# A change to a kernel

A Trainium2 kernel in raw Bass. Each change is traced through the code before it is run; then its result is given, and at the end why.

## The inputs

The reference program's inputs, by name, type and shape:

~~~text
x: float32 [4, 128, 64, 64]
L0_conv_g_w: float32 [64, 128]
L0_conv_g_b: float32 [64]
L0_conv_theta_w: float32 [64, 128]
L0_conv_theta_b: float32 [64]
L0_conv_phi_w: float32 [64, 128]
L0_conv_phi_b: float32 [64]
L0_conv_W_w: float32 [128, 64]
L0_conv_W_b: float32 [128]
L1_conv_Wq: float32 [128, 128]
L1_conv_bq: float32 [128]
L1_conv_Wk: float32 [128, 128]
L1_conv_bk: float32 [128]
L1_conv_Wv: float32 [128, 128]
L1_conv_bv: float32 [128]
~~~

## The kernel

This version passes the check below. Parts that the changes do not touch are left out, as marked.

~~~python
from contextlib import ExitStack
import concourse.bass as bass
from concourse import mybir
ALU = mybir.AluOpType
ACT = mybir.ActivationFunctionType
AX = mybir.AxisListType
F32 = mybir.dt.float32
F32R = mybir.dt.float32r
P = 128
QB = 512
KT = 128
TPG = 2
GC = TPG * QB
SUB = QB // P
P_BUFS = 8
SHARP_BUFS = 6
SLOTS_0 = (2, 3, 4, 5, 0, 1, 6, 7)
SHARED_BUFS = 2
HI_SLOTS = (2, 3, 0, 1)
LAG = 3
BATCH = 2
BATCH_AT = 1
PIECES_AT = [[3 if s in three else 2 if s < 14 else 0 for s in range(16)]
             for three in ((6, 8, 10, 12), (7, 8, 10, 12))]
PAIRS_AT = (((5, 11), (0, 3, 5, 7, 9, 11, 13), (1, 3, 5, 7, 9, 11, 13)),
            ((), tuple(range(14)), (12, 13)))
BEHIND_FIRST = (("g", 0), ("phi", 2), ("phi", 3), ("g", 1), ("phi", 4), ("phi", 5), ("g", 2), ("g", 3),
                ("phi", 6), ("phi", 7), ("g", 4), ("g", 5), ("g", 6), ("g", 7), ("busy", 1), ("busy", 2))
MOVED = (0, 1, 2, 14, 15)
SEED_0 = 0
SENT_0 = (4, 8, 12)
ADDED_0 = (1, 2, 3, 5, 6, 7, 9, 10, 11, 13, 14, 15)
TAKE_AT = 3
FOLD_AT = {None: (None, None), 0: (1, 1), 1: (3, 2)}
DEN_AT = 5
RDEN_AT, RDEN_AT_PAIRS = 8, 9
OUT_AT, OUT_AT_PAIRS = 10, 11
FINISH_AT = (11, 9)
PHI_AT, G_AT = (11, 9), (13, 12)
OPEN_PHI_AT, OPEN_G_AT = 2, 4
K_AT, V_AT = 11, 11
MOVES_AT = ({6: 0, 8: 1, 10: 2, 12: 3, 14: 4}, {1: 5, 3: 6, 5: 7})
NEXT_Q_AT, NEXT_Q_AT_PAIRS = 14, 15
DIAG_AT = 14
ROW_AT = 15
K_LO_AT = 12
V_LO_AT = 13
WHOLE_CHUNK = 1
WHOLE = (2, 3)
HALVED = tuple(s for s in range(16) if s not in WHOLE)
SEEDS = 2
SEED_AT = {2: 0, 3: 2}
SENT = tuple(range(4, 16))
class Stage:
    def __init__(self, t, layer, b, keys, prev=None, prev_nth=None, prev_b=None, prepares=None, made=None,
                 made_keys=None, prepared_before=None, nxt=None, opening=False, late_values=False):
        self.t, self.layer, self.b, self.keys = t, layer, b, keys
        self.prev, self.prev_nth, self.prev_b = prev, prev_nth, prev_b
        self.prepares, self.made, self.made_keys = prepares, made, made_keys
        self.prepared_before, self.nxt = prepared_before, nxt
        self.opening, self.late_values = opening, late_values
class Step:
    def __init__(self, stage, i, i_known, blocks):
        self.stage, self.layer, self.b, self.i, self.i_known = stage, stage.layer, stage.b, i, i_known
        self.parity = i_known % 2
        self.g = stage.t * blocks + i
        self.nth = self.b * blocks + i
        self.opens = i_known == 0
        self.prev = stage.prev if self.opens else self.layer
        self.prev_nth = stage.prev_nth if self.opens else self.nth - 1
        self.prev_b = stage.prev_b if self.opens else self.b
        self.prev_i = blocks - 1 if self.opens else i - 1
        last = i_known == blocks - 1
        self.nxt = self.layer if not last else stage.nxt[0] if stage.nxt else None
        self.nxt_b = self.b if not last else stage.nxt[1] if stage.nxt else None
        self.nxt_keys = stage.keys if not last else stage.nxt[2] if stage.nxt else None
        self.new_keys = last
        self.ends = self.nxt is None
        self.by_pair = self.nxt == 0
        self.moved = MOVED if self.layer == 0 and self.by_pair and self.prev != 1 else ()
        self.groups_before = 2 * blocks * (i_known + (blocks if stage.late_values else 0))
        self.next_q = None
        if i_known < blocks - 2:
            self.next_q = (self.layer, self.b, i + 2)
        elif stage.nxt:
            self.next_q = (stage.nxt[0], stage.nxt[1], i_known + 2 - blocks)
CONST_PARTS = (("wt_theta", P), ("wt_phi", P), ("wt_g", P // 2), ("vec", 8), ("g_bias", 2),
               ("wt_out", P), ("wt_q", P), ("wk", P), ("wt_v", P), ("idt", P))
FIRST_CONSTS = 5
def build(nc, x, consts, out):
    B, C, N = x.shape
    IC = P // 2
    assert C == P and 2 * IC == P and N % (2 * QB) == 0
    BLOCKS = N // QB
    TILES = N // KT
    GROUPS = TILES // TPG
    PIECES = SUB * BLOCKS
    PAIRS = PIECES // 2
    HALF = QB // 2
# ... lines 100 to 102 left out
    ADDS = len(ADDED_0)
    assert sorted((SEED_0,) + SENT_0 + ADDED_0) == list(range(GROUPS))
    TPC = QB // KT
    SCALES = (1.0, float(C) ** -0.5)
    X_PARTS = 4
    pieces = [(t, c) for c in range(BLOCKS) for t in range(SUB)]
    pairs = [(t, c) for c in range(BLOCKS // 2) for t in range(SUB)]
    with ExitStack() as ctx:
        def sb(name, shape, dt=F32):
            return ctx.enter_context(nc.sbuf_tensor(name, shape, dt))
        def sem(name):
            return ctx.enter_context(nc.semaphore(name))
        mid = nc.dram_tensor("mid", [B, C, N], F32, kind="Internal").ap()
        scores = ctx.enter_context(nc.psum_tensor("scores", [P, 2, GC], F32))
        rough = ctx.enter_context(nc.psum_tensor("rough", [P, GC], F32))
        acc_out = ctx.enter_context(nc.psum_tensor("acc_out", [P, 2, QB], F32))
# ... lines 119 to 163 left out
        TH_B, PHI_B, OUT_B, Q_B, K_B, V_B, K_S = (vec[:, i:i + 1] for i in range(7))
        def first_image(c):
            return probs[:, 0:4].rearrange("p a (h c) -> p (a h) c", c=QB)[:, c]
# ... lines 167 to 217 left out
        def cols(t, i, n=QB):
            return t[:, bass.ds(i * n, n)] if not isinstance(i, int) else t[:, i * n:(i + 1) * n]
        def image(t, b):
            return t[b] if isinstance(b, int) else t[bass.ds(b, 1)].rearrange("a c n -> (a c) n")
        def settle(eng):
            eng.sem_inc(s_settled[eng], 1)
        def held(c):
            return cols((g_vals, hold)[c // 4], c % 4)
        def rd(ap):
            return ap.bitcast(F32)
        def run_stage(eng, stage, block):
            def step(i, i_known):
                block(Step(stage, i, i_known, BLOCKS))
            for i in range(BLOCKS):
                step(i, i)
        def run_all(eng, block):
            last = BLOCKS - 1
            run_stage(eng, Stage(0, 0, 0, keys=0, prepares="phi", made=1, made_keys=1, nxt=(0, 1, 1), opening=True), block)
            run_stage(eng, Stage(1, 0, 1, keys=1, prev=0, prev_nth=last, prev_b=0, prepares="kv", made=0,
                                 made_keys=0, prepared_before="phi", nxt=(1, 0, 0)), block)
            for b in range(B - 2):
                run_stage(eng, Stage(2 * b + 2, 1, b, keys=0, prev=0, prev_nth=(b + 1) * BLOCKS + last, prev_b=b + 1,
                                     prepares="phi", made=b + 2, made_keys=1, prepared_before="kv",
                                     nxt=(0, b + 2, 1)), block)
                run_stage(eng, Stage(2 * b + 3, 0, b + 2, keys=1, prev=1, prev_nth=b * BLOCKS + last,
                                     prev_b=b, prepares="kv", made=b + 1, made_keys=0, prepared_before="phi",
                                     nxt=(1, b + 1, 0)), block)
            run_stage(eng, Stage(2 * B - 2, 1, B - 2, keys=0, prev=0, prev_nth=(B - 1) * BLOCKS + last, prev_b=B - 1,
                                 prepares="late", made=B - 1, made_keys=1, prepared_before="kv",
                                 nxt=(1, B - 1, 1)), block)
            run_stage(eng, Stage(2 * B - 1, 1, B - 1, keys=1, prev=1, prev_nth=(B - 2) * BLOCKS + last, prev_b=B - 2,
                                 late_values=True), block)
        def slot(st, s):
            return (st.groups_before + s) % SHARP_BUFS if st.layer else SLOTS_0[s % P_BUFS]
        def hi_part(s):
            return p_hi[:, HI_SLOTS[s % len(HI_SLOTS)]]
        def used(g, s):
            return g * GROUPS + s + 1 + P_BUFS
        def added(nth, s):
            return nth * ADDS + max(ADDED_0.index(s), 1) + P_BUFS
        def joined(nth):
            return nth * ADDS + ADDS + P_BUFS
        def sent_0(nth, s):
            return 16 * (nth * len(SENT_0) + SENT_0.index(s) + 1)
        def summed_0(eng, nth, s):
            if s == SEED_0:
                eng.wait_ge(s_copied, 16 * nth + 16)
            elif s in SENT_0:
                eng.wait_ge(s_sent_0, sent_0(nth, s))
            else:
                eng.wait_ge(s_plus, added(nth, s))
        def seeded(nth, s):
            return nth * SEEDS + s // 2 + 1
        def sent(nth, s):
            return 16 * (nth * len(SENT) // TPG + (s - SENT[0]) // TPG + 1)
        def v_lows(b, c):
            return b * (BLOCKS - 1) + v_chunk(c) + 1
        def v_chunk(c):
            return c - (c > WHOLE_CHUNK)
        def whole_of(g, s):
            return g * GROUPS + s + 3
        def summed(eng, nth, s):
            if s < 2 * SEEDS:
                eng.wait_ge(s_seed, seeded(nth, s))
            else:
                eng.wait_ge(s_sent[s % TPG], sent(nth, s))
# ... lines 284 to 309 left out
        def moves(g):
            t, i = divmod(g, BLOCKS)
            return layer_of(t) == 0 and not (t >= 3 and i == 0) and not (t >= 1 and i == BLOCKS - 1)
        def moved_until(g, s):
            return len(MOVED) * sum(moves(n) for n in range(g)) + MOVED.index(s) + 1
        def shifted(nth, s):
            return nth * GROUPS + s + 1
# ... lines 317 to 342 left out
        def halved(nth, s):
            return nth * len(HALVED) + HALVED.index(s) + 1
        def rden_at(st):
            return RDEN_AT_PAIRS if st.layer == 0 and st.by_pair and st.prev == 0 else RDEN_AT
        def before(st):
            return st.prev, st.g - 1, st.prev_nth, 1 - st.parity
        def two_banks(m):
            return cols(rough, m % 2)
        rough_pair = rough[:].rearrange("p (h c) -> p h c", c=QB)
        pair_banks = (rough_pair, acc_out[:])
        def half(h):
            return slice(h * IC, (h + 1) * IC)
        def tiles_of_half(src, h):
            return src.rearrange("p (a h k) -> p a h k", h=TPG, k=KT)[:, :, h]
        def layer_of(t):
            return 0 if t < 2 else 1 if t == 2 * B - 1 else 1 - t % 2
        def rough_until(g):
            return sum((PAIRS, PIECES)[layer_of(n // BLOCKS)] for n in range(g + 1))
        block = ctx.enter_context(nc.Block())
        @block.sync
        def _(sp):
# ... lines 364 to 369 left out
            def load_q(g, layer, b, i):
                sp.wait_ge(p_q, g)
                if layer == 1:
                    sp.wait_ge(s_mid, (b * BLOCKS + i) * 16 + 48)
                settle(sp)
                sp.dma_start(x_q[:], cols(image((x, mid)[layer], b), i)).then_inc(s_xq, 16)
            def load_residual(g, layer, b, i):
                sp.wait_ge(s_done, g + 2)
                settle(sp)
                sp.dma_start(x_res[:], cols(image((x, mid)[layer], b), i)).then_inc(s_xres, 16)
            def store_mid(b, i):
                settle(sp)
                sp.dma_start(cols(image(mid, b), i), mid_new[:]).then_inc(s_mid, 16)
            def store_out(b, i):
                settle(sp)
                sp.dma_start(cols(image(out, b), i), result[:]).then_inc(s_stored, 16)
            def load_kv(st, layer, c):
                if layer == 1:
                    sp.wait_ge(s_mid, (st.stage.made * BLOCKS + c) * 16 + 48)
                settle(sp)
                sp.dma_start(x_kv[:], cols(image((x, mid)[layer], st.stage.made), c)).then_inc(s_xkv, 16)
            def phi_read(chunks):
                sp.wait_ge(p_phi, chunks)
                sp.wait_ge(p_g, chunks)
            def kv_read(chunks):
                sp.wait_ge(h_k, chunks)
                sp.wait_ge(p_v, chunks)
            def load_prep(st):
                kind, made = st.stage.prepares, st.stage.made
                if kind is None:
                    return
                if st.stage.opening:
# ... lines 402 to 415 left out
            def copy_probs(st):
                sp.wait_ge(s_whole, whole_of(st.g, SEED_0))
                if st.prev == 0:
                    sp.wait_ge(s_plus, joined(st.prev_nth))
                elif st.prev == 1:
                    sp.wait_ge(s_fold, st.g)
                settle(sp)
                sp.dma_start(sent_sums[:, 0], probs[:, slot(st, SEED_0)]).then_inc(s_copied, 16)
            def block_program(st):
# ... lines 425 to 427 left out
                if st.layer == 0:
                    copy_probs(st)
                if st.prev is not None:
                    sp.wait_ge(s_done, st.g + 2)
                    if st.prev == 1:
# ... lines 433 to 446 left out
        def _(pe):
            mm = nc.tensor.matmul
            def project(place, w, src, done):
                mm(place, w, src, start=True, stop=True).then_inc(done, 1)
            def project_halves(place, src):
                for h in range(TPG):
                    last = mm(place[half(h), 0:HALF].rearrange("p (a k) -> p a k", k=KT), wt_phi[:, half(h)],
                              tiles_of_half(src, h), start=True, stop=True)
                last.then_inc(p_phi, 1)
            def project_keys(place, w, src, done):
                width = w.shape[1]
                for k in range(TPC):
                    last = mm(place[:, k * width:(k + 1) * width], src[:, k * KT:(k + 1) * KT], w,
                              start=True, stop=True)
                last.then_inc(done, 1)
            def next_queries(g, layer, place):
                pe.wait_ge(s_xq, 16 * g)
                project(place, (wt_theta, wt_q)[layer], x_q[:], p_q)
            def rough_piece(keys, parity, piece, place):
                t, c = piece
                mm(place, qry_a[:, parity, t * P:(t + 1) * P], cols(keys, c), start=True, stop=True).then_inc(s_rough, 1)
            def rough_of_pair(keys, parity, pair, places):
                t, c = pair
                for h in range(TPG):
                    last = mm(places[:, h], qry_a[half(h), parity, t * P:(t + 1) * P], cols(keys, c)[half(h)],
                              start=True, stop=True)
                last.then_inc(s_rough, 1)
            def shift_row(g, parity):
                pe.wait_ge(s_diag, g + 1)
                pe.wait_ge(s_done, g + 1)
                mm(acc_out[:, parity], ones_r[:], diag[:, parity], start=True, stop=True).then_inc(s_row, 1)
            def score_group(st, s, between=None):
                if st.layer == 1 and s >= 2:
                    pe.wait_ge(s_shifted, shifted(st.nth, s - 2))
                elif s < 2 and st.prev == 1:
                    pe.wait_ge(s_shifted, shifted(st.prev_nth, GROUPS + s - 2))
                elif s - 2 in st.moved:
                    pe.wait_ge(s_moved, moved_until(st.g, s - 2))
                elif s < 2 and st.prev == 0 and moves(st.g - 1) and GROUPS + s - 2 in MOVED:
                    pe.wait_ge(s_moved, moved_until(st.g - 1, GROUPS + s - 2))
                else:
                    pe.wait_ge(s_whole, whole_of(st.g, s - 2))
                hi, lo = keys_a[st.stage.keys], keys_b[st.stage.keys]
                g, parity = st.g, st.parity
                qa, qb = qry_a[:, parity], qry_b[:, parity]
                if st.layer == 0:
                    k = slice(s * KT, (s + 1) * KT)
                    products = [(hi[:, k], qa), (lo[:, k], qa), (hi[:, k], qb)]
                    if s not in st.moved:
                        products.append((share[:], shift_rows[:, parity]))
                    for n, (keys, qry) in enumerate(products):
                        if s == 0 and n == 2:
                            pe.wait_ge(l_q, g + 1)
                        if n == 3 and between is not None:
                            between()
                        if s == 0 and n == 3:
                            pe.wait_ge(s_row_sb, g + 1)
                        for h in range(TPG):
                            last = mm(scores[:, s % 2, h * QB:(h + 1) * QB], keys[half(h)], qry[half(h)],
                                      start=n == 0, stop=n == len(products) - 1)
                    last.then_inc(s_scores, 1)
                    return
                for h in range(TPG):
                    k = slice((s * TPG + h) * KT, (s * TPG + h + 1) * KT)
                    place = scores[:, s % 2, h * QB:(h + 1) * QB]
                    if h == 1 and between is not None:
                        between()
                    mm(place, hi[:, k], qa, start=True, stop=False)
                    mm(place, lo[:, k], qa, start=False, stop=False)
                    if s == 0 and h == 0:
                        pe.wait_ge(l_q, g + 1)
                    last = mm(place, hi[:, k], qb, start=False, stop=True)
                last.then_inc(s_scores, 1)
            def halved_values(b, first_block, g, nth, parity, s):
                if s == 0:
                    pe.wait_ge(s_done, g + 1)
                    pe.wait_ge(s_row_sb, g + 1)
                if first_block:
                    pe.wait_ge(l_v, v_lows(b, s // TPG))
                pe.wait_ge(s_p_lo, halved(nth, s))
                for h in range(TPG):
                    k = slice((s % TPG * TPG + h) * KT, (s % TPG * TPG + h + 1) * KT)
                    hi, lo = v_hi[:, v_chunk(s // TPG), k], v_lo[:, v_chunk(s // TPG), k]
                    at = slice(h * QB, (h + 1) * QB)
                    tile = s * TPG + h
                    mm(acc_out[:, parity], hi, hi_part(s)[:, at], start=tile == 0, stop=False)
                    mm(acc_out[:, parity], hi, p_lo[:, s % len(HI_SLOTS), at], start=False, stop=False)
                    last = mm(acc_out[:, parity], lo, hi_part(s)[:, at], start=False, stop=tile == TILES - 1)
                last.then_inc(s_used, 1)
            def value_batch(vals, g, parity, first):
                if first == 0:
                    pe.wait_ge(s_done, g + 1)
                    pe.wait_ge(s_row_sb, g + 1)
                for s in range(first, first + BATCH):
                    pe.wait_ge(s_whole, whole_of(g, s))
                    for h in range(TPG):
                        p = probs[:, SLOTS_0[s % P_BUFS], h * QB:(h + 1) * QB]
                        last = mm(acc_out[h * IC:(h + 1) * IC, parity], cols(vals, s * TPG + h, IC), p,
                                  start=s == 0, stop=s == GROUPS - 1)
                    last.then_inc(s_used, 1)
            def value_group(st, s):
                pe.wait_ge(s_whole, whole_of(st.g, s))
                for h in range(TPG):
                    p = probs[:, slot(st, s), h * QB:(h + 1) * QB]
                    last = mm(acc_out[:, st.parity], cols(v_vals, s % TPG * TPG + h, KT), p,
                              start=False, stop=False)
                last.then_inc(s_used, 1)
            def values(st, s):
                if s < LAG and st.prev == 1:
                    halved_values(st.prev_b, False, st.g - 1, st.prev_nth, 1 - st.parity, GROUPS + s - LAG)
                if s == BATCH_AT and st.prev == 0:
                    first = st.stage.opening or (st.opens and st.layer == 0)
                    value_batch(g_first if first else g_vals, st.g - 1, 1 - st.parity, GROUPS - BATCH)
                if s >= LAG and st.layer == 1 and s - LAG in WHOLE:
                    if st.opens:
                        pe.wait_ge(h_v, st.b * BLOCKS + WHOLE_CHUNK + 1)
                    value_group(st, s - LAG)
                elif s >= LAG and st.layer == 1:
                    halved_values(st.b, st.opens, st.g, st.nth, st.parity, s - LAG)
                if s > BATCH and s % BATCH == BATCH_AT and st.layer == 0:
                    value_batch(g_first if st.stage.opening else g_vals, st.g, st.parity, s - BATCH - BATCH_AT)
            def denominators(g, parity):
                pe.wait_ge(s_y, g + 1)
                pe.wait_ge(s_fold, g + 1)
                for t in range(SUB):
                    last = mm(acc_out[:, parity, 2 * t:2 * t + 2], total[:, t * P:(t + 1) * P], ones[:, 0:2],
                              start=True, stop=True)
                last.then_inc(s_den, 1)
            def reciprocal_rows(g, parity):
                pe.wait_ge(s_rdiag, 2 * g + 2)
                mm(acc_out[:, parity], ones_r[:], rdiag[:, 0], start=True, stop=False)
                mm(acc_out[:, parity], ones_r[:], rdiag[:, 1], start=False, stop=True).then_inc(s_rden, 1)
            def out_projection(g, parity):
                pe.wait_ge(s_norm, g + 1)
                mm(acc_out[:, parity], wt_out, o_sb[:], start=True, stop=True).then_inc(s_wy, 1)
            def small_products():
                pe.wait_ge(s_late_const, 16)
                mm(rough[:, QB:QB + 2], wk, ones[:, 0:2], start=True, stop=True)
                mm(rough[:, QB + 2:QB + 4], wt_out, g_bias, start=True, stop=True).then_inc(s_small, 1)
            def busy(n):
                for _ in range(n):
                    mm(scores[:, 0, 0:QB], ones[:], total[:], start=True, stop=True)
            def first_phi(c):
                if c >= 2:
                    pe.wait_ge(h_phi, c - 1)
                if c % 2 == 0:
                    pe.wait_ge(s_x0[c // 2], 16)
                project_halves(scores[:, c % 2, 0:QB], first_image(c))
            def first_g(c):
                if c >= 2:
                    pe.wait_ge(h_g, c - 1)
                project_keys(scores[:, c % 2, QB:GC], wt_phi_g, first_image(c), p_g)
            def first_pair(m):
                t, c = pairs[m]
                if m == 0:
                    pe.wait_ge(l_q, 1)
                if t == 0:
                    pe.wait_ge(h_phi, 2 * c + 2)
                if m >= 2:
                    pe.wait_ge(s_reduced, m)
                rough_of_pair(keys_a[0], 0, pairs[m], pair_banks[m % 2])
# ... lines 608 to 633 left out
            def block_program(st):
                at = PIECES_AT[st.layer] if st.nxt == 1 else [0] * GROUPS
                mid, before_values, behind_values = PAIRS_AT[st.layer] if st.by_pair else ((), (), ())
                free_bank = acc_out[:, 1 - st.parity]
                stage = st.stage
                m = 0
                def piece():
                    nonlocal m
                    t, c = pieces[m]
                    if m == 0:
                        pe.wait_ge(h_q, st.g + 2)
                    if m == 1:
                        pe.wait_ge(l_q, st.g + 2)
                    if t == 0 and st.new_keys:
                        pe.wait_ge(s_k_hi, st.nxt_b * BLOCKS + c + 1)
                    pe.wait_ge(s_reduced, rough_until(st.g) + max(m, 1))
                    rough_piece(keys_a[st.nxt_keys], 1 - st.parity, pieces[m], two_banks(m))
                    m += 1
                def pair():
                    nonlocal m
                    t, c = pairs[m]
                    if m == 0:
                        pe.wait_ge(h_q, st.g + 2)
                        pe.wait_ge(l_q, st.g + 2)
                        if st.prev is None:
                            pe.wait_ge(s_diag, st.g + 1)
                    if t == 0 and st.new_keys:
                        pe.wait_ge(h_phi, st.nxt_b * BLOCKS + 2 * c + 2)
                    pe.wait_ge(s_reduced, rough_until(st.g) + m + 1)
                    rough_of_pair(keys_a[st.nxt_keys], 1 - st.parity, pairs[m], rough_pair)
                    m += 1
                def project_phi(c, n):
                    pe.wait_ge(s_xkv, 16 * n + 16)
                    pe.wait_ge(s_done, st.g + 2)
                    project_halves(free_bank, x_kv[:])
                def project_g(c):
                    pe.wait_ge(h_phi, stage.made * BLOCKS + c + 1)
                    project_keys(free_bank, wt_g, x_kv[:], p_g)
                for s in range(GROUPS):
                    if s == 0 and st.opens and st.layer == 0 and st.prev is not None:
                        pe.wait_ge(h_g, (st.b + 1) * BLOCKS)
                        pe.wait_ge(l_phi, (st.b + 1) * BLOCKS + 1)
                    if s == 0 and st.opens and st.layer == 1:
                        pe.wait_ge(l_k, (st.b + 1) * BLOCKS + 1)
                    pieces_first = st.layer == 0 and st.nxt == 1 and s > 0 and s % BATCH != BATCH_AT
                    if pieces_first:
                        for _ in range(min(at[s], 2)):
                            piece()
                    score_group(st, s, pair if s in mid else piece if st.layer == 1 and at[s] == 3 and st.nxt == 1 else None)
                    if st.nxt == 1 and not pieces_first:
                        for _ in range(min(at[s], 2)):
                            piece()
                    if st.layer == 1 and s in before_values:
                        pair()
                    if st.by_pair and st.layer == 0 and s == NEXT_Q_AT_PAIRS and st.next_q:
                        pe.wait_ge(s_reduced, rough_until(st.g + 1) + 1)
                        next_queries(st.g + 2, st.next_q[0], two_banks(1))
                    if s == ROW_AT and st.nxt is not None:
                        if stage.prepares == "kv":
                            pe.wait_ge(h_v, stage.made * BLOCKS + st.i + 1)
                            if st.i != WHOLE_CHUNK:
                                pe.wait_ge(l_v, v_lows(stage.made, st.i))
                        if stage.opening and st.i_known < BLOCKS - 1:
                            pe.wait_ge(h_g, BLOCKS + st.i + 2)
                        if stage.prepares == "phi" and not stage.opening:
                            pe.wait_ge(h_g, stage.made * BLOCKS + st.i + 1)
                        if stage.prepares == "late":
                            pe.wait_ge(h_hold, st.i + 1)
                        shift_row(st.g + 1, 1 - st.parity)
                    if st.prev is not None:
                        layer, g, nth, parity = before(st)
                        if s == DEN_AT:
                            denominators(g, parity)
                        if layer == 0 and s == (OUT_AT_PAIRS if st.layer == 0 and st.by_pair else OUT_AT):
                            out_projection(g, parity)
                    if st.layer == 0 and s in before_values:
                        pair()
                    values(st, s)
                    if s == rden_at(st) and st.prev is not None:
                        reciprocal_rows(st.g - 1, 1 - st.parity)
                    if st.layer == 0 and at[s] == 3:
                        piece()
                    if stage.opening and st.opens:
                        if s == OPEN_PHI_AT:
                            project_phi(0, 0)
                        if s == OPEN_G_AT:
                            project_g(0)
                    if stage.prepares == "phi" and not (stage.opening and st.new_keys):
                        c, n = (st.i + 1, st.i + 1) if stage.opening else (st.i, st.g)
                        if s == PHI_AT[st.prev or 0]:
                            project_phi(c, n)
                        if s == G_AT[st.prev or 0]:
                            project_g(c)
                    if s == V_AT and stage.prepares in ("kv", "late"):
                        pe.wait_ge(s_xkv, 16 * st.g + 16)
                        pe.wait_ge(s_done, st.g + 2)
                        project_keys(free_bank, wt_v, x_kv[:], p_v)
                    if s in behind_values:
                        pair()
                    if s == NEXT_Q_AT and st.next_q and not (st.by_pair and st.layer == 0):
                        pe.wait_ge(s_reduced, rough_until(st.g + 1) + 1)
                        next_queries(st.g + 2, st.next_q[0], two_banks(1))
                if st.ends:
                    for s in range(GROUPS - LAG, GROUPS):
                        halved_values(st.b, False, st.g, st.nth, st.parity, s)
                    denominators(st.g, st.parity)
                    reciprocal_rows(st.g, st.parity)
            run_all(pe, block_program)
        @block.scalar
        def _(act):
            def copy(dst, src, bias=None, scale=1.0):
                if bias is None:
                    return nc.scalar.activation(dst, src, ACT.Copy)
                return nc.scalar.activation(dst, src, ACT.Identity, bias=bias, scale=scale)
            def scaled(dst, src, scale):
                return nc.scalar.activation(dst, src, ACT.Copy, scale=scale)
            def take_q_hi(g, layer, parity, src):
                act.wait_ge(p_q, g + 1)
                copy(qry_a[:, parity], src, (TH_B, Q_B)[layer]).then_inc(h_q, 1)
            def take_phi(n, keys, c, src, buf):
                act.wait_ge(p_phi, n + 1)
                copy(buf[:, 0:HALF], src[:, 0:HALF], PHI_B)
                copy(cols(keys_a[keys], c, HALF), src[:, 0:HALF], PHI_B).then_inc(h_phi, 1)
            def take_g(n, vals, c, src):
                act.wait_ge(p_g, n + 1)
                copy(cols(vals, c, TPC * IC), src[:, 0:TPC * IC]).then_inc(h_g, 1)
            def make_k(n, keys, c, src):
                act.wait_ge(l_k, n + 1)
                copy(cols(keys_a[keys], c), src, K_B, K_S).then_inc(s_k_hi, 1)
                copy(whole[:], src, K_B, K_S).then_inc(h_k, 1)
            def take_v(n, c, src):
                act.wait_ge(p_v, n + 1)
                copy(v_vals[:] if c == WHOLE_CHUNK else v_hi[:, v_chunk(c)], src).then_inc(h_v, 1)
            def hold_v(n, c, src):
                act.wait_ge(p_v, n + 1)
                copy(held(c), src).then_inc(h_hold, 1)
            def move_v(g, c):
                act.wait_ge(s_used, used(g, TPG * c + 1))
                act.wait_ge(h_hold, c + 1)
                copy(v_vals[:] if c == WHOLE_CHUNK else v_hi[:, v_chunk(c)], held(c)).then_inc(h_v, 1)
            def shift_to_row(g, parity):
                act.wait_ge(s_row, g + 1)
                copy(shift_rows[:, parity], acc_out[:, parity]).then_inc(s_row_sb, 1)
            def reciprocal_diag(g, part):
                act.wait_ge(s_rparts, 2 * g + part + 1)
                for t in range(SUB):
                    last = scaled(rdiag[:, part, t * P:(t + 1) * P], idt, rd(rparts[:, part, t:t + 1]))
                last.then_inc(s_rdiag, 1)
            def take_output(g, parity):
                act.wait_ge(s_used, (g + 1) * GROUPS + P_BUFS)
                act.wait_ge(s_done, g + 2)
                copy(o_sb[:], acc_out[:, parity]).then_inc(s_y, 1)
            def probs_shifted(st, s):
                act.wait_ge(s_shifted, shifted(st.nth, s))
                place = probs[:, slot(st, s)]
                if s in HALVED:
                    ahead = len(HI_SLOTS)
                    act.wait_ge(s_used, used(st.g, s - ahead) if s >= ahead else used(st.g - 1, s + GROUPS - ahead))
                    if st.prev == 0 and HI_SLOTS[s % ahead] < SHARED_BUFS and s < P_BUFS:
                        act.wait_ge(s_plus, added(st.prev_nth, GROUPS - SHARED_BUFS + HI_SLOTS[s % ahead]))
                    nc.scalar.activation(hi_part(s), place, ACT.Exp, scale=SCALES[1])
                nc.scalar.activation(place, place, ACT.Exp, scale=SCALES[1]).then_inc(s_whole, 1)
            def probs_moved(st, s):
                act.wait_ge(s_moved, moved_until(st.g, s))
                place = probs[:, slot(st, s)]
                nc.scalar.activation(place, place, ACT.Exp, scale=SCALES[0]).then_inc(s_whole, 1)
            def probs_direct(st, s):
                act.wait_ge(s_scores, st.g * GROUPS + s + 1)
                probs_free_0(act, st, s)
                nc.scalar.activation(probs[:, slot(st, s)], scores[:, s % 2], ACT.Exp,
                                     scale=SCALES[0]).then_inc(s_whole, 1)
            act.wait_ge(s_set, 1)
            nc.scalar.activation(o_sb[:, 0:2], ones[:, 0:2], ACT.Exp)
            act.wait_ge(s_const, 16)
            take_q_hi(0, 0, 0, rough[:, 0:QB])
            for kind, n in (("phi", 0), ("phi", 1)) + BEHIND_FIRST:
                if kind == "phi":
                    if n >= 2:
                        act.wait_ge(l_phi, n)
                    take_phi(n, 0, n, scores[:, n % 2, 0:QB], (whole, x_kv)[n % 2])
                elif kind == "g":
                    act.wait_ge(p_g, n + 1)
                    copy(cols(g_first, n, TPC * IC).rearrange("p (a k) -> p a k", k=IC),
                         scores[:, n % 2, QB:GC].rearrange("p (a k) -> p a k", k=P)[:, :, IC:P]).then_inc(h_g, 1)
            shift_to_row(0, 0)
            take_q_hi(1, 0, 1, rough[:, 0:QB])
            act.wait_ge(s_vec, 2)
            def block_program(st):
                free_bank = acc_out[:, 1 - st.parity]
                stage = st.stage
                def prepare_phi(c, s, phi_at, g_at):
                    n = stage.made * BLOCKS + c
                    if s == phi_at + 1:
                        act.wait_ge(l_phi, n + 1)
                        if st.opens and not stage.opening:
                            act.wait_ge(l_k, (stage.made - 1) * BLOCKS + 1)
                        take_phi(n, stage.made_keys, c, free_bank, whole)
                    if s == g_at + 1:
                        take_g(n, g_vals, c, free_bank)
                def prepare_k(s):
                    if s == K_AT:
                        act.wait_ge(s_xkv, 16 * st.g + 16)
                        if st.opens and stage.prepares == "kv":
                            act.wait_ge(l_phi, (stage.made + 2) * BLOCKS + 1)
                        make_k(stage.made * BLOCKS + st.i, stage.made_keys, st.i, x_kv[:])
                for s in range(GROUPS):
                    late_row = st.layer == 0 and st.by_pair
                    if s == ROW_AT and st.nxt is not None and not late_row:
                        shift_to_row(st.g + 1, 1 - st.parity)
                    if s == TAKE_AT and st.prev is not None:
                        layer, g, _, parity = before(st)
                        take_output(g, parity)
                    if s in st.moved and s < GROUPS - 2:
                        probs_moved(st, s)
                    elif st.layer == 0 and s not in st.moved:
                        probs_direct(st, s)
                    if s == ROW_AT and late_row:
                        shift_to_row(st.g + 1, 1 - st.parity)
                    if s == GROUPS - 1 and st.next_q:
                        act.wait_ge(s_scores, (st.g + 1) * GROUPS)
                        take_q_hi(st.g + 2, st.next_q[0], st.parity, two_banks(1))
                    if s in st.moved and s == GROUPS - 1:
                        probs_moved(st, s - 1)
                        probs_moved(st, s)
                    if st.layer == 1:
                        probs_shifted(st, s)
                    if s in (DEN_AT + 1, DEN_AT + 2) and st.prev is not None:
                        reciprocal_diag(st.g - 1, s - DEN_AT - 1)
                    if stage.opening and st.opens:
                        prepare_phi(0, s, OPEN_PHI_AT, OPEN_G_AT)
                    if stage.prepares == "phi" and not (stage.opening and st.new_keys):
                        prepare_phi(st.i + 1 if stage.opening else st.i, s, PHI_AT[st.prev or 0], G_AT[st.prev or 0])
                    if stage.prepares in ("kv", "late"):
                        prepare_k(s)
                    if s == V_AT + 1 and stage.prepares == "kv":
                        take_v(stage.made * BLOCKS + st.i, st.i, free_bank)
                    if s == V_AT + 1 and stage.prepares == "late":
                        hold_v(stage.made * BLOCKS + st.i, st.i, free_bank)
                    if stage.prepares == "late" and st.new_keys and s in MOVES_AT[0]:
                        move_v(st.g, MOVES_AT[0][s])
                    if stage.late_values and st.opens and s in MOVES_AT[1]:
                        move_v(st.g - 1, MOVES_AT[1][s])
                if st.ends:
                    take_output(st.g, st.parity)
                    reciprocal_diag(st.g, 0)
                    reciprocal_diag(st.g, 1)
            run_all(act, block_program)
        @block.vector
        def _(dve):
            def reduce_piece(n, piece, src):
                t, c = piece
                dve.wait_ge(s_rough, n + 1)
                nc.vector.reduce_max(piece_max[:, t, c:c + 1], src, AX.X).then_inc(s_reduced, 1)
            def reduce_pair(n, pair, src):
                t, c = pair
                dve.wait_ge(s_rough, n + 1)
                nc.vector.reduce_max(piece_max[:, t, TPG * c:TPG * (c + 1)], src, AX.X).then_inc(s_reduced, 1)
            def split_q(g, layer, parity, src):
                dve.wait_ge(h_q, g + 1)
                nc.vector.scalar_tensor_tensor(out=qry_b[:, parity], in0=src, scalar=(TH_B, Q_B)[layer],
                                               in1=rd(qry_a[:, parity]), op0=ALU.add,
                                               op1=ALU.subtract).then_inc(l_q, 1)
            def shift(g, parity):
                dve.wait_ge(s_reduced, rough_until(g) + 1)
                nc.vector.reduce_max(query_max, piece_max[:], AX.X).then_inc(s_qmax, 1)
                dve.wait_ge(s_qmax, g + 1)
                nc.vector.tensor_tensor(
                    diag[:, parity].rearrange("p (t c) -> p t c", c=P),
                    neg_ident[:].unsqueeze(1).to_broadcast([P, SUB, P]),
                    query_max.unsqueeze(2).to_broadcast([P, SUB, P]), ALU.mult).then_inc(s_diag, 1)
            def shift_scores(st, s):
                dve.wait_ge(s_scores, st.g * GROUPS + s + 1)
                probs_free_1(dve, st, s)
                dve.wait_ge(s_row_sb, st.g + 1)
                nc.vector.tensor_tensor(
                    probs[:, slot(st, s)].rearrange("p (h c) -> p h c", c=QB),
                    scores[:, s % 2].rearrange("p (h c) -> p h c", c=QB),
                    rd(shift_rows[:, st.parity]).unsqueeze(1).to_broadcast([P, TPG, QB]), ALU.add).then_inc(s_shifted, 1)
            def move_scores(st, s):
                dve.wait_ge(s_scores, st.g * GROUPS + s + 1)
                probs_free_0(dve, st, s)
                dve.wait_ge(s_row_sb, st.g + 1)
                nc.vector.tensor_tensor(
                    probs[:, slot(st, s)].rearrange("p (h c) -> p h c", c=QB),
                    scores[:, s % 2].rearrange("p (h c) -> p h c", c=QB),
                    rd(shift_rows[:, st.parity]).unsqueeze(1).to_broadcast([P, TPG, QB]), ALU.add).then_inc(s_moved, 1)
            def split_v(n, c, src):
                dve.wait_ge(h_v, n + 1)
                nc.vector.tensor_tensor(v_lo[:, v_chunk(c)], src, rd(v_hi[:, v_chunk(c)]),
                                        ALU.subtract).then_inc(l_v, 1)
            def reciprocals(g, parity):
                dve.wait_ge(s_den, g + 2)
                den = acc_out[:, parity, 0:2 * SUB].rearrange("p (t c) -> p t c", c=2)[:, :, 0:1]
                rcol = acc_out[:, parity, 2 * SUB:3 * SUB]
                nc.vector.reciprocal(rcol.unsqueeze(2), den).then_inc(s_rcol, 1)
                dve.wait_ge(s_rcol, g + 1)
                nc.vector.tensor_copy(rparts[:, 0], rcol).then_inc(s_rparts, 1)
                dve.wait_ge(s_rparts, 2 * g + 1)
                nc.vector.tensor_tensor(rparts[:, 1], rcol, rd(rparts[:, 0]), ALU.subtract).then_inc(s_rparts, 1)
            def normalise(layer, g, nth, parity):
                dve.wait_ge(s_rden, g + 1)
                if layer == 0:
                    nc.vector.tensor_tensor(o_sb[:], o_sb[:], acc_out[:, parity], ALU.mult).then_inc(s_norm, 1)
                else:
                    nc.vector.tensor_tensor(acc_out[:, parity], o_sb[:], acc_out[:, parity],
                                            ALU.mult).then_inc(s_norm, 1)
            def finish(layer, g, nth, parity):
                dve.wait_ge(s_xres, 16 * g + 16)
                if layer == 0:
                    dve.wait_ge(s_wy, nth + 1)
                    dve.wait_ge(s_mid, 16 * nth + 32)
                    src, dst, bias = acc_out[:, parity], mid_new[:], OUT_B
                else:
                    dve.wait_ge(s_norm, g + 1)
                    dve.wait_ge(s_stored, 16 * nth + 16)
                    src, dst, bias = acc_out[:, parity], result[:], V_B
                nc.vector.scalar_tensor_tensor(out=dst, in0=src, scalar=bias, in1=x_res[:],
                                               op0=ALU.add, op1=ALU.add).then_inc(s_done, 1)
            for free, n in ((s_reduced, 1), (s_whole, 2), (s_plus, P_BUFS),
                            (s_den, 1), (s_used, P_BUFS), (s_done, 2), (s_stored, 16),
                            (s_mid, 32), (l_phi, 1), (l_k, 1)):
                dve.sem_inc(free, n)
            nc.vector.memset(ones[:], 1.0).then_inc(s_set, 1)
            nc.vector.memset(total[:], 1.0).then_inc(s_fill, 1)
            dve.wait_ge(s_set, 1)
            nc.vector.tensor_copy(ones_r[:], ones[:]).then_inc(s_ones_r, 1)
            dve.wait_ge(s_const, 16)
            split_q(0, 0, 0, rough[:, 0:QB])
            for m, pair in enumerate(pairs):
                reduce_pair(m, pair, pair_banks[m % 2])
                if m == 0:
                    dve.wait_ge(s_late_const, 16)
                    nc.vector.tensor_scalar(neg_ident[:], idt, -1.0, None, ALU.mult).then_inc(s_neg, 1)
            dve.wait_ge(s_neg, 1)
            shift(0, 0)
            dve.wait_ge(s_small, 1)
            nc.vector.tensor_copy(K_S, rough[:, QB:QB + 1]).then_inc(s_vec, 1)
            nc.vector.tensor_tensor(OUT_B, rough[:, QB + 2:QB + 3], vec[:, 7:8], ALU.add).then_inc(s_vec, 1)
            dve.wait_ge(s_vec, 2)
            split_q(1, 0, 1, rough[:, 0:QB])
            def block_program(st):
                at = PIECES_AT[st.layer] if st.nxt == 1 else [0] * GROUPS
                mid, before_values, behind_values = PAIRS_AT[st.layer] if st.by_pair else ((), (), ())
                m = 0
                def reduce(places, s):
                    nonlocal m
                    if s in places:
                        reduce_pair(rough_until(st.g) + m, pairs[m], rough_pair)
                        m += 1
                for s in range(GROUPS):
                    if st.prev is not None:
                        layer, g, nth, parity = before(st)
                        if s == DEN_AT + 1:
                            reciprocals(g, parity)
                        if s == rden_at(st) + 1:
                            normalise(layer, g, nth, parity)
                    reduce(mid, s)
                    if st.prev is not None and s == FINISH_AT[st.prev]:
                        finish(*before(st))
                    if s == DIAG_AT and st.nxt is not None:
                        shift(st.g + 1, 1 - st.parity)
                    if st.layer == 1 and at[s] == 3:
                        reduce_piece(rough_until(st.g) + m, pieces[m], two_banks(m))
                        m += 1
                    if s in st.moved:
                        move_scores(st, s)
                    if st.layer == 1:
                        shift_scores(st, s)
                    for _ in range(min(at[s], 2)):
                        reduce_piece(rough_until(st.g) + m, pieces[m], two_banks(m))
                        m += 1
                    if st.layer == 0 and at[s] == 3:
                        reduce_piece(rough_until(st.g) + m, pieces[m], two_banks(m))
                        m += 1
                    reduce(before_values, s)
                    if s == V_LO_AT and st.stage.prepares == "kv" and st.i != WHOLE_CHUNK:
                        split_v(st.stage.made * BLOCKS + st.i, st.i, acc_out[:, 1 - st.parity])
                    reduce(behind_values, s)
                if st.next_q:
                    split_q(st.g + 2, st.next_q[0], st.parity, two_banks(1))
                if st.ends:
                    fold(dve, st.layer, st.g, st.nth)
                    reciprocals(st.g, st.parity)
                    normalise(st.layer, st.g, st.nth, st.parity)
                    finish(st.layer, st.g, st.nth, st.parity)
            run_all(dve, block_program)
        @block.gpsimd
        def _(pool):
            def lo_part(dst, w, hi, done):
                nc.gpsimd.tensor_tensor(dst, w, rd(hi), ALU.subtract).then_inc(done, 1)
            def split_phi(n, keys, c, buf):
                pool.wait_ge(h_phi, n + 1)
                lo_part(cols(keys_b[keys], c, HALF), buf[:, 0:HALF], cols(keys_a[keys], c, HALF), l_phi)
            def split_k(n, keys, c):
                pool.wait_ge(h_k, n + 1)
                lo_part(cols(keys_b[keys], c), whole[:], cols(keys_a[keys], c), l_k)
            def split_held(n, c):
                pool.wait_ge(h_v, n + 1)
                lo_part(v_lo[:, v_chunk(c)], held(c), v_hi[:, v_chunk(c)], l_v)
            def split_probs(st, s):
                pool.wait_ge(s_whole, whole_of(st.g, s))
                lo_part(p_lo[:, s % len(HI_SLOTS)], probs[:, slot(st, s)], hi_part(s), s_p_lo)
            def seed(st, s):
                pool.wait_ge(s_whole, whole_of(st.g, s + 1))
                if st.prev is not None:
                    pool.wait_ge(s_fold, st.g)
                nc.gpsimd.tensor_tensor(sent_sums[:, s // 2], probs[:, slot(st, s)], probs[:, slot(st, s + 1)],
                                        ALU.add).then_inc(s_seed, 1)
            def send_0(st, s):
                pool.wait_ge(s_whole, whole_of(st.g, s))
                if s == SENT_0[0]:
                    pool.wait_ge(s_copied, 16 * st.nth + 16)
                else:
                    pool.wait_ge(s_sent_0, sent_0(st.nth, SENT_0[SENT_0.index(s) - 1]))
                settle(pool)
                nc.gpsimd.dma_start(sent_sums[:, 0], probs[:, slot(st, s)], accum_op=ALU.add).then_inc(s_sent_0, 16)
            def send(st, s):
                pool.wait_ge(s_whole, whole_of(st.g, s))
                if s - TPG not in SENT:
                    pool.wait_ge(s_seed, seeded(st.nth, 2 * (s - SENT[0])))
                else:
                    pool.wait_ge(s_sent[s % TPG], sent(st.nth, s - TPG))
                settle(pool)
                nc.gpsimd.dma_start(sent_sums[:, s % TPG], probs[:, slot(st, s)],
                                    accum_op=ALU.add).then_inc(s_sent[s % TPG], 16)
            nc.gpsimd.memset(share[:].bitcast(F32), 1.0 / IC).then_inc(s_ones, 1)
            for c in range(BLOCKS):
                split_phi(c, 0, c, (whole, x_kv)[c % 2])
            def block_program(st):
                stage = st.stage
                for s in range(GROUPS):
# ... lines 1065 to 1092 left out
def kernel(x, L0_conv_g_w, L0_conv_g_b, L0_conv_theta_w, L0_conv_theta_b, L0_conv_phi_w, L0_conv_phi_b,
# ... lines 1094 to 1097 left out
    def turned(w):
        return np.asarray(w).T
    def twice(a):
        return np.concatenate([a, a], axis=0)
    def column(v):
        return np.asarray(v).reshape(-1, 1)
    def wide(a):
        return np.concatenate([a, a], axis=1)
# ... lines 1106 to 1123 left out
    args = {n: nc.dram_tensor(n, a.shape, mybir.dt.from_np(a.dtype), kind="ExternalInput").ap()
            for n, a in arrays.items()}
    out = nc.dram_tensor("out", arrays["x"].shape, F32, kind="ExternalOutput").ap()
# ... lines 1127 to 1130 left out
~~~

## The check

Each version is built for the chip and then run in the instruction-level simulator with its race detector on. The run must end, and the outputs must be finite and agree with the reference within bounds. A version can fail by a data race, a semaphore race, a deadlock, NaN or inf, wrong values, a read of memory that it has not written, or a refusal by the build. The simulator fills memory that was never written with NaN and refuses most reads of bytes that still belong to an earlier tile.

## Change 1, to the kernel above

~~~diff
--- before.py
+++ after.py
@@ -26,7 +26,7 @@
             ((), tuple(range(14)), (12, 13)))
 BEHIND_FIRST = (("g", 0), ("phi", 2), ("phi", 3), ("g", 1), ("phi", 4), ("phi", 5), ("g", 2), ("g", 3),
                 ("phi", 6), ("phi", 7), ("g", 4), ("g", 5), ("g", 6), ("g", 7), ("busy", 1), ("busy", 2))
-MOVED = (0, 1, 2, 14, 15)
+MOVED = (0, 1, 2, 5, 7, 9, 11, 14, 15)
 SEED_0 = 0
 SENT_0 = (4, 8, 12)
 ADDED_0 = (1, 2, 3, 5, 6, 7, 9, 10, 11, 13, 14, 15)
@@ -688,7 +688,7 @@
                     if st.by_pair and st.layer == 0 and s == NEXT_Q_AT_PAIRS and st.next_q:
                         pe.wait_ge(s_reduced, rough_until(st.g + 1) + 1)
                         next_queries(st.g + 2, st.next_q[0], two_banks(1))
-                    if s == ROW_AT and st.nxt is not None:
+                    def row():
                         if stage.prepares == "kv":
                             pe.wait_ge(h_v, stage.made * BLOCKS + st.i + 1)
                             if st.i != WHOLE_CHUNK:
@@ -700,6 +700,8 @@
                         if stage.prepares == "late":
                             pe.wait_ge(h_hold, st.i + 1)
                         shift_row(st.g + 1, 1 - st.parity)
+                    if s == ROW_AT and st.nxt is not None and not st.moved:
+                        row()
                     if st.prev is not None:
                         layer, g, nth, parity = before(st)
                         if s == DEN_AT:
@@ -709,6 +711,8 @@
                     if st.layer == 0 and s in before_values:
                         pair()
                     values(st, s)
+                    if s == ROW_AT and st.moved:
+                        row()
                     if s == rden_at(st) and st.prev is not None:
                         reciprocal_rows(st.g - 1, 1 - st.parity)
                     if st.layer == 0 and at[s] == 3:
@@ -847,13 +851,14 @@
                         probs_moved(st, s)
                     elif st.layer == 0 and s not in st.moved:
                         probs_direct(st, s)
-                    if s == ROW_AT and late_row:
+                    if s == ROW_AT and late_row and not st.moved:
                         shift_to_row(st.g + 1, 1 - st.parity)
                     if s == GROUPS - 1 and st.next_q:
                         act.wait_ge(s_scores, (st.g + 1) * GROUPS)
                         take_q_hi(st.g + 2, st.next_q[0], st.parity, two_banks(1))
                     if s in st.moved and s == GROUPS - 1:
                         probs_moved(st, s - 1)
+                        shift_to_row(st.g + 1, 1 - st.parity)
                         probs_moved(st, s)
                     if st.layer == 1:
                         probs_shifted(st, s)
@@ -995,7 +1000,8 @@
                     if st.layer == 1 and at[s] == 3:
                         reduce_piece(rough_until(st.g) + m, pieces[m], two_banks(m))
                         m += 1
-                    if s in st.moved:
+                    behind_pair = s > 0 and s in before_values
+                    if s in st.moved and not behind_pair:
                         move_scores(st, s)
                     if st.layer == 1:
                         shift_scores(st, s)
@@ -1006,6 +1012,8 @@
                         reduce_piece(rough_until(st.g) + m, pieces[m], two_banks(m))
                         m += 1
                     reduce(before_values, s)
+                    if s in st.moved and behind_pair:
+                        move_scores(st, s)
                     if s == V_LO_AT and st.stage.prepares == "kv" and st.i != WHOLE_CHUNK:
                         split_v(st.stage.made * BLOCKS + st.i, st.i, acc_out[:, 1 - st.parity])
                     reduce(behind_values, s)
~~~

### Trace

1. The hunks, in order.
 - `MOVED` grows from 5 to 9 entries (adds 5, 7, 9, 11). It feeds `st.moved`, `moved_until`, `s_moved`, `s_whole`, the `scores` banks and `probs` slots.
 - PE: the row block becomes `row()`, covering `h_v`, `l_v`, `h_g`, `h_hold`, `s_diag`, `s_done`, `acc_out[:, 1 - parity]` and `s_row`. It is called at the old place when `not st.moved`.
 - PE: in moved steps `row()` is called behind `values(st, 15)`.
 - ACT: the late `shift_to_row` is skipped in moved steps and placed between `probs_moved` of 14 and of 15.
 - DVE: `move_scores` is skipped at its old place when `behind_pair`.
 - DVE: `move_scores` then runs behind `reduce(before_values, s)`. This touches `rough`, `piece_max`, `s_reduced`, `scores` and `probs`.

2. Which steps use the longer tuple? `self.moved = MOVED if self.layer == 0 and self.by_pair and self.prev != 1 else ()`. The opening step g=0 has layer 0, `nxt` = 0 and `prev` None, so it is moved. `moves(0)`: t=0, i=0 gives True. At t=0, i=7, `nxt` is (0,1,1), so it is moved too, and `moves` is True there because its last clause needs t>=1. At t=1, i=7, `nxt` is 1, and `moves` is False. The two definitions agree.

3. `s_moved` counts: `moved_until(0, s)` is now 0→1, 1→2, 2→3, 5→4, 7→5, 9→6, 11→7, 14→8, 15→9. DVE runs `move_scores` once per such s, in ascending order, on either side of the new test. For g=1 the base is 9. The counts match.

4. `s_whole` order: ACT calls `probs_moved(5)` in iteration 5 between `probs_direct` of 4 and of 6, since 5 < 14. Groups 14 and 15 are issued in iteration 15. Ascending order is kept, so `whole_of(g, s)` = 16g+s+3 holds.

5. The row move: can PE's later `row()` block ACT? In iteration 15 PE issues `score_group(15)`, which waits for `s_whole` of group 13. It then issues `value_batch` first=12, which waits for groups 12 and 13, and then `shift_row`. ACT issues `probs_moved(14)`, which needs `s_moved` 8, and then waits for `s_row`. PE needs nothing from groups 14 or 15 before `row()`. The next step's `score_group(0)` waits for `s_moved` of 14, a DVE increment. The ACT copy into `shift_rows[:, 1 - parity]` keeps its parity. No cycle comes from this hunk by itself.

6. Products of the newly moved groups. `products` holds three entries, and the fourth is appended only `if s not in st.moved`. Groups 5, 7, 9 and 11 now have n = 0, 1, 2, with stop at n == 2. The row is added instead by `move_scores`, which waits for `s_row_sb` ≥ g+1. The arithmetic is complete: PE omits the row and DVE adds it.

7. What else hangs on n == 3? `if n == 3 and between is not None: between()`. The caller passes `pair if s in mid`, and for layer 0 `mid` is (5, 11). Does a moved group 5 still issue its pair? With only n = 0..2 the condition is never true. Neither group 5 nor group 11 calls `pair()`, although both did before the change, when neither was in `MOVED`.

8. PE pair count in g=0:
 - s=0 before_values: 1
 - s=1 behind_values: 2
 - s=3 before and behind: 4
 - s=5: 6 (mid lost)
 - s=7: 8
 - s=9: 10
 - s=11: 12 (mid lost)
 - s=13: 14

 The total is 14. DVE's `reduce(mid, s)` is unchanged, so DVE wants 2+7+7 = 16 (`PAIRS` with 32 pieces). `m` in PE is the same `nonlocal` counter, so the pairs issued are numbers 0..13 and DVE's demands shift late by one after 5 and by two after 11.

9. Does the run stop before the end of the step?
 - DVE at s=5: the mid reduce takes pair 5 (PE's before_values pair of 5). The before reduce takes pair 6, PE's behind pair of 5. That pair lies behind `value_batch` first=2, needing groups 2 and 3, which ACT can finish. Then `move_scores(5)` runs.
 - DVE's behind reduce at 5 wants pair 7. PE issues it behind `score_group(7)`, which waits for `s_moved` ≥ 4, already given. So it proceeds.
 - s=7: the before reduce takes pair 8, then `move_scores(7)`. The behind reduce wants 9, issued at PE s=9 after `s_moved` ≥ 5, given.
 - s=9: likewise pair 10, move, then pair 11 from PE s=11 after `s_moved` ≥ 6, given.

10. s=11, continuing. DVE's mid reduce takes pair 12, PE's behind pair of 11. Then `reduce(before_values, 11)` waits for pair 13. Only after it does the new placement run `move_scores(11)`, since 11 > 0 and 11 is in before_values. PE issues pair 13 at s=13, in the before_values call, behind `score_group(st, 13)`. There s-2 = 11 is in `st.moved`, so PE waits for `s_moved` ≥ `moved_until(0, 11)` = 7. The value is 6.

11. Can anything break this? `s_rough` is incremented in this step only by PE's pairs, and `s_moved` only by DVE's `move_scores` in the printed lines. PE waits for DVE's seventh move. DVE's queue stands at its wait for PE's thirteenth pair, and the move is behind that wait. The cycle is closed. Without this cycle the step would still lack pairs 15 and 16 for DVE at s=13, and `shift(1, …)` needs all 16 reductions.

12. Could a race come earlier? Each `pair()` waits for `s_reduced` ≥ `rough_until(g) + m + 1`, the previous reduction, so `rough` stays ordered even with shifted positions. Each `scores` bank is reused two groups later after `s_moved` or `s_whole`, both attached to the reader's own instruction. The Trainium skill's PSUM page asks for exactly such an engine-attached increment, guarded by bank. The `probs` slot guard for the added DVE writes is in `probs_free_0`, which is left out, so it cannot be settled here. Operands are the same shapes as the existing moved groups: one PSUM input and an SBUF broadcast, legal on VectorE.

13. Weighing: the certain fault is the lost `between()` for groups 5 and 11. It leaves `s_rough` short and locks PE at `score_group(13)` against DVE at its group 11 reduction in the first step, on every schedule. The row reordering and the counts close. The unseen `probs` guard is only an open point. The forecast is a hang.

Verdict before the run: it deadlocks (chance of passing: 3 in 100).

### Result

The version deadlocked.

~~~text
DeadlockException: Deadlock detected!
simulate(): machine quiescent with 42 timeline(s) still parked — deadlock:
  core 0 I-1379: parked on SemWait { wait: SyncWait { sync_type: semaphore, id: 141, ant_name: Some("s_moved"), wait_mode: sem_ge_imm, wait_value: Some(7), wait_reg: None }, receive_overhead_ns: 29 }
  core 0 I-19154: parked on SemWait { wait: SyncWait { sync_type: semaphore, id: 141, ant_name: Some("s_moved"), wait_mode: sem_ge_imm, wait_value: Some(7), wait_reg: None }, receive_overhead_ns: 8 }
~~~

## Trying a fix

Steps 7 to 11 found this fault: `if n == 3` skips `between()` for moved groups 5 and 11. The wait for 7 on `s_moved` is `score_group(13)` waiting for group 11's move, `moved_until(0, 11)`. The repair must issue both pairs even where `products` has three entries.

~~~diff
--- before.py
+++ after.py
@@ -498,5 +498,5 @@
                         if s == 0 and n == 2:
                             pe.wait_ge(l_q, g + 1)
-                        if n == 3 and between is not None:
+                        if n == len(products) - 1 and between is not None:
                             between()
                         if s == 0 and n == 3:
~~~

Groups 5 and 11 issue their pairs before their last product, so PE again issues 16 pairs. DVE's reductions at group 11 find theirs before `score_group(13)`, and `move_scores(11)` follows. Groups with four products keep their order. The pair writes `rough`, apart from the open `scores` banks, and waits for the previous reduction. The hidden risk is the left-out `probs_free_0` and the gpsimd waits for the newly moved groups; existing moved groups already use that guard, so passing is likely. Chance of passing: 88 in 100.

The patched version passed the check.

The pass confirms that the two lost calls were the whole fault that this check could see; the patched version was not run on a chip. The message prints two parked waits for 7 on `s_moved`, and the code has two that ask for it: PE's in `score_group(13)` and ACT's in `probs_moved(11)`. The second hangs on the same missing `move_scores(11)` and is a consequence of the cycle, not a part of it. The patch cures the fault; the two restored `pair()` calls bring back their own waits on `s_reduced`, and no wait is added that the kernel before the change did not have. It keeps all nine moved groups and gives up nothing of the change. The row hunk and the new place of `move_scores` were not tested alone, so neither is proven on its own. No other printed hook hangs on `n == 3` for a moved group: the remaining such test also asks for `s == 0` and guards the row product that moved groups leave out.

## Why change 1 failed

The rule comes from the code: PE must issue as many pairs as DVE reduces, and no pair may stand behind a PE wait for work that DVE's queue holds behind that pair's reduction. Before the change groups 5 and 11 had four products, so the index 3 was always reached. The hangs page of the Trainium skill names unsatisfiable semaphore waits as a cause of hangs, so a chip would hang too (not run).

The trace in hindsight. The forecast was right, and by the true cause. Step 7 found the test that is never reached, and steps 8 to 11 carried the counts to the wait that the message shows. Recounted, these deciding steps hold.

Step 12 left the `probs` guard open because `probs_free_0` is left out. The patched version keeps the same added moves and passes, so the simulator found no race there; for the chip the point stays open. The shortage of pairs 15 and 16 in step 11 is also gone, since the mid calls bring the total back to 16.

To carry over. When a list that selects a shorter instruction sequence grows, check every hook keyed to an index in the longer sequence, and count per step the increments that one engine still issues against those that the other awaits.
